# A change to a kernel

A Trainium2 kernel in Tile for eight cores. Each change is traced through the code before it is run; then its result is given, and at the end why.

## The inputs

From the reference program:

~~~python
kernel_name = 'mk_adaln_d1_jaxref_r8_065c93'
~~~

The reference program's inputs, by name, type and shape, before any split over the cores:

~~~text
L0_attn_hidden_states: bfloat16 [4, 1024, 128]
L0_attn_q_a: bfloat16 [16, 128, 64]
L0_attn_q_b: bfloat16 [16, 64, 8]
L0_attn_k_a: bfloat16 [16, 128, 64]
L0_attn_k_b: bfloat16 [16, 64, 8]
L0_attn_v_w: bfloat16 [128, 128]
L0_attn_v_b: bfloat16 [128]
L0_attn_o_w: bfloat16 [128, 128]
L0_attn_o_b: bfloat16 [128]
L0_ffn_gate_w: bfloat16 [128, 8]
L0_ffn_bias: bfloat16 [8]
L0_ffn_up_w: bfloat16 [8, 128, 512]
L0_ffn_up_b: bfloat16 [8, 512]
L0_ffn_down_w: bfloat16 [8, 512, 128]
L0_ffn_down_b: bfloat16 [8, 128]
L0_ffn_sw_up: bfloat16 [128, 512]
L0_ffn_sb_up: bfloat16 [512]
L0_ffn_sw_down: bfloat16 [512, 128]
L0_ffn_sb_down: bfloat16 [128]
L0_c: bfloat16 [4, 128]
L0_wmod: bfloat16 [128, 768]
~~~

## The kernel

This version passes the check below.

~~~python
import numpy as np
import concourse.bass as bass
import concourse.tile as tile
from concourse import mybir
BF = mybir.dt.bfloat16
F32 = mybir.dt.float32
I32 = mybir.dt.int32
AF = mybir.ActivationFunctionType
OP = mybir.AluOpType
AX = mybir.AxisListType
ET = mybir.EngineType
P = 128
H = 16
NE = 8
SCALE = float(1.0 / np.sqrt(8.0))
def input_shard_spec():
    return {
        "L0_attn_hidden_states": (("core_a", "core_b"), None, None),
        "L0_c": (("core_a", "core_b"), None),
    }
def bank_kinds(hf):
    kinds = []
    if hf == 1:
        for s in range(4):
            for jp in range(2):
                kinds.append([(s, 2 * jp, 2, 0, 256, 0, False)])
    b = 4 * hf
    for jp in range(2):
        kinds.append([(b, 2 * jp, 2, 0, 256, 0, True)])
    for jp in range(2):
        kinds.append([(b + 1, 2 * jp, 2, 64, 192, 0, True), (b + 3, 2 * jp, 2, 192, 64, 384, True)])
    kinds.append([(b + 2, 0, 4, 128, 128, 0, True)])
    return kinds
def kernel(tc, ins, outs):
    nc = tc.nc
    I = {k[3:]: v for k, v in ins.items()}
    out = outs[0]
    pid = nc.partition_id()
    par = nc.snap(pid % 2, min_val=0, max_val=1)
    mask_np = np.zeros((2, P, 64), np.float32)
    for c in range(2):
        for j in range(64):
            mask_np[c, : 4 * (j // 2) + 2 * c + j % 2 + 1, j] = 1.0
    mask_d = nc.inline_tensor(mask_np, name="maskc")
    with (
        tc.tile_pool(name="const", bufs=1) as cp,
        tc.tile_pool(name="work", bufs=2) as wp,
        tc.tile_pool(name="pt", bufs=4) as ptp,
        tc.tile_pool(name="small", bufs=4) as sp,
        tc.tile_pool(name="ps3", bufs=1, space=bass.MemoryType.PSUM) as ps3,
        tc.tile_pool(name="ps2", bufs=1, space=bass.MemoryType.PSUM) as ps2,
        tc.tile_pool(name="psY", bufs=2, space=bass.MemoryType.PSUM) as psY,
        tc.tile_pool(name="psM", bufs=1, space=bass.MemoryType.PSUM) as psM,
    ):
        def t3():
            return ps3.tile([P, 3, 512], F32, name="S3", tag="S3")
        def t2():
            return ps2.tile([P, 2, 512], F32, name="S2", tag="S2")
        def tY():
            return psY.tile([P, 512], F32, name="Y", tag="Y")
        def tM(shape=(P, 512), dt=F32):
            return psM.tile(list(shape), dt, name="M", tag="M")
        x_sb = cp.tile([P, 2, 4, P], BF, name="x_sb")
        xv = I["attn_hidden_states"][0].rearrange("(f p i) d -> f p i d", f=2, i=4)
        nc.sync.dma_start(out=x_sb[:, 0], in_=xv[0])
        c_col = cp.tile([P, 1], BF, name="c_col")
        nc.scalar.dma_start(out=c_col[:], in_=I["c"].rearrange("o k -> k o"))
        wmod = cp.tile([P, 768], BF, name="wmod")
        nc.scalar.dma_start(out=wmod[:], in_=I["wmod"][:, :])
        qa = cp.tile([P, H, 64], BF, name="qa")
        ka = cp.tile([P, H, 64], BF, name="ka")
        nc.sync.dma_start(out=ka[:], in_=I["attn_k_a"].rearrange("h d r -> d h r"))
        qb = cp.tile([P, 8, 16], BF, name="qb")
        kb = cp.tile([P, 8, 16], BF, name="kb")
        nc.vector.memset(kb[:], 0.0)
        nc.vector.memset(qb[:], 0.0)
        for (t_, nm) in ((kb, "attn_k_b"), (qb, "attn_q_b")):
            v_ = I[nm].rearrange("(p two) r e -> two r p e", two=2)
            for h2 in range(2):
                nc.gpsimd.dma_start(out=t_[64 * h2:64 * h2 + 64, :, 8 * h2:8 * h2 + 8], in_=v_[h2])
        nc.sync.dma_start(out=qa[:], in_=I["attn_q_a"].rearrange("h d r -> d h r"))
        ident = cp.tile([P, P], BF, name="ident")
        nc.gpsimd.memset(ident[:], 0.0)
        nc.gpsimd.affine_select(out=ident[:], in_=ident[:], compare_op=OP.not_equal, fill=1.0, base=0, pattern=[[-1, P]], channel_multiplier=1)
        vaug = [cp.tile([P, 4, H, 32], BF, name=f"vaug{f}") for f in range(2)]
        nc.gpsimd.memset(vaug[0][:], 1.0)
        vw = cp.tile([P, P], BF, name="vw")
        nc.sync.dma_start(out=vw[:], in_=I["attn_v_w"][:, :])
        mask = cp.tile([P, 64], BF, name="mask")
        nc.gpsimd.dma_start(out=mask[:], in_=mask_d[bass.ds(par, 1)].rearrange("o p j -> p (o j)"))
        nc.gpsimd.memset(vaug[1][:], 1.0)
        nc.sync.dma_start(out=x_sb[:, 1], in_=xv[1])
        ow = cp.tile([P, P], BF, name="ow")
        nc.sync.dma_start(out=ow[:], in_=I["attn_o_w"][:, :])
        vb_col = cp.tile([P, 1], BF, name="vb_col")
        nc.sync.dma_start(out=vb_col[:], in_=I["attn_v_b"].rearrange("(k o) -> k o", o=1))
        ob_col = cp.tile([P, 1], BF, name="ob_col")
        nc.sync.dma_start(out=ob_col[:], in_=I["attn_o_b"].rearrange("(k o) -> k o", o=1))
        gate_w = cp.tile([P, NE], BF, name="gate_w")
        nc.sync.dma_start(out=gate_w[:], in_=I["ffn_gate_w"][:, :])
        gbias_row = cp.tile([1, NE], BF, name="gbias_row")
        nc.sync.dma_start(out=gbias_row[:], in_=I["ffn_bias"].rearrange("(o e) -> o e", o=1))
        upw = cp.tile([P, NE + 1, 512], BF, name="upw")
        dnw = cp.tile([P, NE + 1, 4, P], BF, name="dnw")
        nc.sync.dma_start(out=upw[:, NE], in_=I["ffn_sw_up"][:, :])
        nc.sync.dma_start(out=dnw[:, NE], in_=I["ffn_sw_down"].rearrange("(p c) d -> p c d", c=4))
        upb = cp.tile([P, NE + 1, 4], BF, name="upb")
        nc.sync.dma_start(out=upb[:, 0:NE], in_=I["ffn_up_b"].rearrange("e (p c) -> p e c", c=4))
        nc.sync.dma_start(out=upb[:, NE], in_=I["ffn_sb_up"].rearrange("(p c) -> p c", c=4))
        dnb = cp.tile([1, NE + 1, 2, P], BF, name="dnb")
        for i in range(2):
            nc.sync.dma_start(out=dnb[:, 0:NE, i], in_=I["ffn_down_b"].rearrange("(o e) d -> o e d", o=1))
            nc.sync.dma_start(out=dnb[:, NE, i], in_=I["ffn_sb_down"].rearrange("(o d) -> o d", o=1))
        for e in range(0, NE, 2):
            nc.sync.dma_start(out=upw[:, e:e + 2], in_=I["ffn_up_w"][e:e + 2].rearrange("e d i -> d e i"))
            nc.sync.dma_start(out=dnw[:, e:e + 2], in_=I["ffn_down_w"][e:e + 2].rearrange("e (p c) d -> p e c d", c=4))
        ones = cp.tile([P, P], BF, name="ones")
        nc.vector.memset(ones[:], 1.0)
        silu = sp.tile([P, 1], F32, name="silu")
        nc.scalar.activation(silu[:], c_col[:], AF.Tanh, scale=0.5)
        nc.vector.tensor_scalar(silu[:], silu[:], 0.5, 0.5, OP.mult, OP.add)
        nc.vector.tensor_tensor(silu[:], silu[:], c_col[:], OP.mult)
        silu3 = cp.tile([P, 3], BF, name="silu3")
        for k in range(3):
            nc.vector.tensor_copy(silu3[:, k:k + 1], silu[:])
            if k < 2:
                nc.vector.tensor_tensor(silu[:], silu[:], silu3[:, k:k + 1], OP.subtract)
        mod_ps = tY()
        for k in range(6):
            nc.tensor.matmul(mod_ps[:, 3 * k:3 * k + 3], wmod[:, 128 * k:128 * k + 128], silu3[:], start=True, stop=True)
        mod = cp.tile([P, 6], F32, name="mod")
        nc.vector.tensor_reduce(mod[:], mod_ps[:, 0:18].rearrange("p (k t) -> p k t", t=3), AX.X, OP.add)
        cap1 = cp.tile([P, 2], F32, name="cap1")
        nc.vector.tensor_scalar_add(cap1[:], mod[:, 1:5:3], 1.0)
        def rsqrt(v, n):
            y = sp.tile([P, n], F32, name="rsq")
            t = sp.tile([P, n], F32, name="rsqt")
            nc.vector.tensor_scalar(y[:].bitcast(I32), v.bitcast(I32), 1, -1, OP.logical_shift_right, OP.bitwise_xor)
            nc.vector.tensor_scalar_add_int(y[:].bitcast(I32), y[:].bitcast(I32), 0x5F3759DF + 1)
            for _ in range(3):
                nc.vector.scalar_tensor_tensor(t[:], y[:], -0.5, y[:], OP.mult, OP.mult)
                nc.vector.tensor_tensor(t[:], t[:], v, OP.mult)
                nc.vector.scalar_tensor_tensor(y[:], t[:], 1.5, y[:], OP.add, OP.mult)
            return y
        def layernorm(src, n, dst):
            mv = sp.tile([P, n, 2], F32, name="mv")
            for s in range(n):
                st = sp.tile([P, 6], F32, name="st")
                nc.vector.bn_stats(st[:], src[:, s])
                nc.vector.bn_aggr(mv[:, s], st[:])
            ve = sp.tile([P, n], F32, name="ve")
            nc.vector.tensor_scalar_add(ve[:], mv[:, :, 1], 1e-5)
            r = rsqrt(ve[:], n)
            for s in range(n):
                nc.vector.tensor_scalar(dst[:, s], src[:, s], mv[:, s, 0:1], r[:, s:s + 1], OP.subtract, OP.mult)
        Wk = cp.tile([P, P], BF, name="Wk")
        Wq = cp.tile([P, 4, P], BF, name="Wq")
        nc.vector.memset(Wq[:], 0.0)
        def combine(a_, b_, pt, which):
            tp = pt.bitcast(BF) if False else pt
            for pr in range(8):
                nc.tensor.transpose(tp[:, pr], a_[:, 2 * pr:2 * pr + 2].rearrange("d h r -> d (h r)"), ident[:])
            aT = wp.tile([P, 8, P], BF, name="aT")
            nc.vector.tensor_copy(aT[:], tp[:])
            w_ps = tY()
            for pr in range(8):
                nc.tensor.matmul(w_ps[:, 16 * pr:16 * pr + 16], aT[:, pr], b_[:, pr], start=True, stop=True)
            if which == "k":
                nc.vector.tensor_copy(Wk[:], w_ps[:, 0:P])
            else:
                for j in range(4):
                    nc.vector.tensor_copy(
                        Wq[:, j].rearrange("d (i jj e) -> d i jj e", i=4, jj=4)[:, :, j],
                        w_ps[:, 0:P].rearrange("d (i jj e) -> d i jj e", i=4, jj=4)[:, :, j],
                    )
        hT = cp.tile([P, 1024], BF, name="hT")
        kT = [cp.tile([P, 512], BF, name=f"kT{f}") for f in range(2)]
        qT = [cp.tile([P, 4, 256], BF, name=f"qT{f}") for f in range(2)]
        vwT = cp.tile([P, P], BF, name="vwT")
        def prep(f):
            xh = cp.tile([P, 4, P], BF, name=f"xh{f}")
            layernorm(x_sb[:, f], 4, xh)
            yield
            tp = tM((P, 4, P), BF)
            for s in range(4):
                nc.tensor.transpose(tp[:, s], xh[:, s], ident[:])
            nc.vector.tensor_scalar(
                hT[:, 512 * f:512 * f + 512].rearrange("d (p i) -> d i p", i=4),
                tp[:], cap1[:, 0:1], mod[:, 0:1], OP.mult, OP.add)
            yield
            ps = tM()
            nc.tensor.matmul(ps[:], Wk[:], hT[:, 512 * f:512 * f + 512], start=True, stop=True)
            nc.vector.tensor_copy(kT[f][:], ps[:])
            yield
            own = hT[:, 512 * f:512 * f + 512].rearrange("d (p c i) -> d c p i", c=2, i=2)
            for jp in range(2):
                ps = tM()
                for jj in range(2):
                    nc.tensor.matmul(ps[:, 256 * jj:256 * jj + 256], Wq[:, 2 * jp + jj], own[:, bass.ds(par, 1)].rearrange("d c p i -> d (c p) i"), start=True, stop=True)
                nc.vector.tensor_copy(qT[f][:, 2 * jp:2 * jp + 2].rearrange("p j q -> p (j q)"), ps[:])
                yield
            ps = tM()
            for s in range(4):
                nc.tensor.matmul(ps[:, 128 * s:128 * s + 128], hT[:, 512 * f + 128 * s:512 * f + 128 * s + 128], vwT[:], start=True, stop=True)
            nc.vector.tensor_copy(vaug[f][:, :, :, 0:8], ps[:].rearrange("p (s h e) -> p s h e", s=4, h=H))
            yield
        p0 = prep(0)
        next(p0)
        combine(ka, kb, ps3.tile([P, 8, P], BF, name="tpk", tag="S3"), "k")
        combine(qa, qb, ps2.tile([P, 8, P], BF, name="tpq", tag="S2"), "q")
        tv = tY()
        tvb = psY.tile([P, P], BF, name="tvb", tag="Y")
        nc.tensor.transpose(tvb[:], vw[:], ident[:])
        nc.vector.tensor_copy(vwT[:], tvb[:])
        for _ in p0:
            pass
        gg = cp.tile([P, 2], F32, name="gg")
        owgT = cp.tile([P, P], BF, name="owgT")
        brow = cp.tile([1, 2, P], BF, name="brow")
        gb_bc = cp.tile([P, P], F32, name="gb_bc")
        def late_consts():
            sgn = sp.tile([P, 2], F32, name="sgn")
            m2 = mod[:, 2:6:3]
            nc.vector.scalar_tensor_tensor(gg[:], m2, -1.0, m2, OP.mult, OP.max)
            nc.vector.tensor_scalar(sgn[:], m2, 0.0, 2.0, OP.is_ge, OP.mult)
            nc.vector.tensor_scalar_add(sgn[:], sgn[:], -1.0)
            nc.vector.scalar_tensor_tensor(gg[:], gg[:], 0.25, sgn[:], OP.max, OP.mult)
            owg = cp.tile([P, P], BF, name="owg")
            nc.vector.tensor_scalar(owg[:], ow[:], gg[:, 0:1], None, OP.mult)
            obg = cp.tile([P, 1], BF, name="obg")
            nc.vector.tensor_tensor(obg[:], ob_col[:], gg[:, 0:1], OP.mult)
            dgb = cp.tile([P, P], BF, name="dgb")
            nc.vector.tensor_scalar(dgb[:], ident[:], gg[:, 1:2], None, OP.mult)
            tp = tM((P, P), BF)
            nc.tensor.transpose(tp[:], owg[:], ident[:])
            nc.vector.tensor_copy(owgT[:], tp[:])
            yield
            ps = tM()
            nc.tensor.matmul(ps[0:1, 0:P], vb_col[:], owgT[:], start=True, stop=False)
            nc.tensor.matmul(ps[0:1, 0:P], obg[:], ident[:], start=False, stop=True)
            nc.vector.tensor_copy(brow[:, 0], ps[0:1, 0:P])
            nc.vector.tensor_copy(brow[:, 1], ps[0:1, 0:P])
            yield
            ps = tM()
            nc.tensor.matmul(ps[:, 0:P], ones[:], dgb[:], start=True, stop=True)
            nc.vector.tensor_copy(gb_bc[:], ps[:, 0:P])
            yield
        Zall = cp.tile([P, 2, 2, H], F32, name="Zall")
        x1 = [cp.tile([P, 2, P], F32, name=f"x1{f}") for f in range(2)]
        h2T = [cp.tile([P, 2, P], BF, name=f"h2T{f}") for f in range(2)]
        wgt = [cp.tile([P, 2, NE], F32, name=f"wgt{f}") for f in range(2)]
        Ytiles = {}
        def chain(f):
            yT = wp.tile([P, 4, 256], BF, name="yT")
            for jp in range(2):
                nc.vector.tensor_copy(yT[:, 2 * jp:2 * jp + 2].rearrange("p j q -> p (j q)"), Ytiles[f][jp][:])
            yield
            yn = tM((P, 2, 4, P), BF)
            for i2 in range(2):
                for j in range(4):
                    nc.tensor.transpose(yn[:, i2, j], yT[:, j, i2:256:2], ident[:])
            ynr = yn[:].rearrange("p t j (i e) -> p t j i e", e=32)
            Z = Zall[:, f].rearrange("p t (i j) -> p t j i", j=4)
            rz = sp.tile([P, 2, 4, 4], F32, name="rz")
            ynat = wp.tile([P, 2, H, 8], BF, name="ynat")
            for t in range(2):
                nc.vector.tensor_copy(Z[:, t], ynr[:, t, :, :, 8])
                nc.vector.reciprocal(rz[:, t], Z[:, t])
                nc.vector.tensor_tensor(
                    ynat[:, t].rearrange("p (i j) e -> p j i e", j=4), ynr[:, t, :, :, 0:8],
                    rz[:, t].unsqueeze(3).to_broadcast([P, 4, 4, 8]), OP.mult)
            yield
            tp = tM((P, 2, P), BF)
            for t in range(2):
                nc.tensor.transpose(tp[:, t], ynat[:, t].rearrange("p h e -> p (h e)"), ident[:])
            ynT = wp.tile([P, 2, P], BF, name="ynT")
            nc.vector.tensor_copy(ynT[:], tp[:])
            yield
            o_ps = tM()
            nc.tensor.matmul(o_ps[:, 0:256], ones[0:1, :], brow[:].rearrange("o i d -> o (i d)"), start=True, stop=False, skip_group_check=True)
            for t in range(2):
                nc.tensor.matmul(o_ps[:, 128 * t:128 * t + 128], ynT[:, t], owgT[:], start=False, stop=(t == 1), skip_group_check=True)
            nc.vector.tensor_tensor(
                x1[f][:], o_ps[:, 0:256].rearrange("p (i d) -> p i d", i=2),
                x_sb[:, f].rearrange("p (c i) d -> p c i d", c=2)[:, bass.ds(par, 1)].rearrange("p c i d -> p (c i) d"), OP.add)
            xh2 = wp.tile([P, 2, P], BF, name="xh2")
            layernorm(x1[f], 2, xh2)
            yield
            tp = tM((P, 2, P), BF)
            for t in range(2):
                nc.tensor.transpose(tp[:, t], xh2[:, t], ident[:])
            nc.vector.tensor_scalar(h2T[f][:], tp[:], cap1[:, 1:2], mod[:, 3:4], OP.mult, OP.add)
            yield
            g_ps = tM()
            for t in range(2):
                nc.tensor.matmul(g_ps[:, 8 * t:8 * t + 8], h2T[f][:, t], gate_w[:], start=True, stop=False)
                nc.tensor.matmul(g_ps[:, 8 * t:8 * t + 8], ones[0:1, :], gbias_row[:], start=False, stop=True)
            sc = sp.tile([P, 2, NE], F32, name="sc")
            nc.scalar.activation(sc[:], g_ps[:, 0:16].rearrange("p (i e) -> p i e", i=2), AF.Tanh, scale=0.5)
            nc.vector.tensor_scalar(sc[:], sc[:], 0.5, 0.5, OP.mult, OP.add)
            m8 = sp.tile([P, 2, 8], F32, name="m8")
            for t in range(2):
                nc.vector.max(m8[:, t], sc[:, t])
            den = sp.tile([P, 2], F32, name="den")
            nc.vector.scalar_tensor_tensor(den[:], m8[:, :, 0], 1e-6, m8[:, :, 1], OP.add, OP.add)
            nc.vector.reciprocal(den[:], den[:])
            for t in range(2):
                nc.vector.scalar_tensor_tensor(wgt[f][:, t], sc[:, t], m8[:, t, 1:2], sc[:, t], OP.is_ge, OP.mult)
            nc.vector.tensor_tensor(wgt[f][:], wgt[f][:], den[:].unsqueeze(2).to_broadcast([P, 2, NE]), OP.mult)
            yield
        banks = [(f, kind, i) for f in range(2) for kind in bank_kinds(f) for i in range(4)]
        groups = []
        pos = 0
        while pos < len(banks):
            n = 3 if len(groups) % 2 == 0 else 2
            groups.append(banks[pos:pos + n])
            pos += n
        pts = {}
        def qk(g):
            grp = groups[g]
            S = t3() if g % 2 == 0 else t2()
            for pc in range(2):
                for b, (f, kind, i) in enumerate(grp):
                    if pc < len(kind):
                        s, j0, nj, q0, n, off, _ = kind[pc]
                        nc.tensor.matmul(
                            S[:, b, off:off + nj * n],
                            kT[s // 4][32 * i:32 * i + 32, 128 * (s % 4):128 * (s % 4) + 128],
                            qT[f][32 * i:32 * i + 32, j0:j0 + nj, q0:q0 + n],
                            start=True, stop=True)
            nb = len(grp)
            PT = ptp.tile([P, 3, 512], BF, name="PT")
            nc.scalar.activation(PT[:, 0:nb], S[:, 0:nb], AF.Exp, scale=SCALE)
            b = 0
            while b < nb:
                geo = [p[2:] for p in grp[b][1]]
                e = b + 1
                while e < nb and [p[2:] for p in grp[e][1]] == geo:
                    e += 1
                for (s, j0, nj, q0, n, off, diag) in grp[b][1]:
                    if diag:
                        v = PT[:, b:e, off:off + nj * n].rearrange("p b (j n) -> p b j n", n=n)[:, :, :, 0:64]
                        nc.vector.tensor_tensor(v, v, mask[:].unsqueeze(1).unsqueeze(1).to_broadcast([P, e - b, nj, 64]), OP.mult)
                b = e
            pts[g] = PT
        def pv(g):
            grp = groups[g]
            PT = pts.pop(g)
            for pc in range(2):
                for jj in range(4):
                    for b, (f, kind, i) in enumerate(grp):
                        if pc < len(kind) and jj < kind[pc][2]:
                            s, j0, nj, q0, n, off, _ = kind[pc]
                            j = j0 + jj
                            if f not in Ytiles:
                                Ytiles[f] = [tY(), tY()]
                            nc.tensor.matmul(
                                Ytiles[f][j // 2][32 * i:32 * i + 32, 256 * (j % 2) + q0:256 * (j % 2) + q0 + n],
                                vaug[s // 4][:, s % 4, 4 * i + j],
                                PT[:, b, off + jj * n:off + jj * n + n],
                                start=(s == 0 and j % 2 == 0), stop=False,
                                skip_group_check=True)
        def step(gens):
            while gens:
                try:
                    next(gens[0])
                    return
                except StopIteration:
                    gens.pop(0)
        n_a = 4 * len(bank_kinds(0))
        lastA = max(g for g, grp in enumerate(groups) if any(b[0] == 0 for b in grp))
        firstB = min(g for g, grp in enumerate(groups) if any(b[0] == 1 for b in grp))
        fill = [prep(1), late_consts()]
        acc = [cp.tile([P, 2, P], F32, name=f"acc{f}") for f in range(2)]
        mine = [cp.tile([P, 2, P], BF, name=f"mine{f}") for f in range(2)]
        every = [cp.tile([P, 8, 256], BF, name=f"every{f}") for f in range(2)]
        def expert(f, e, k):
            h2f = h2T[f][:].rearrange("d i t -> d (i t)")
            U = (t3() if k % 2 == 0 else t2())
            hact = wp.tile([P, 4, 256], BF, name="hact")
            for c in range(4):
                u = U[:, c // 2, 256 * (c % 2):256 * (c % 2) + 256]
                nc.tensor.matmul(u, upw[:, e, c:512:4], h2f, start=True, stop=True)
                nc.scalar.activation(hact[:, c], u, AF.Gelu, bias=upb[:, e, c:c + 1])
            return hact
        def expert_down(f, e, hact):
            d_ps = tY()
            nc.tensor.matmul(d_ps[:, 0:256], ones[0:1, :], dnb[:, e].rearrange("o i d -> o (i d)"), start=True, stop=False, skip_group_check=True)
            for c in range(4):
                for t in range(2):
                    nc.tensor.matmul(d_ps[:, 128 * t:128 * t + 128], hact[:, c, 128 * t:128 * t + 128], dnw[:, e, c], start=False, stop=(c == 3 and t == 1), skip_group_check=True)
            if e == NE:
                nc.vector.tensor_copy(acc[f][:], d_ps[:, 0:256].rearrange("p (i d) -> p i d", i=2))
            else:
                for t in range(2):
                    nc.vector.scalar_tensor_tensor(acc[f][:, t], d_ps[:, 128 * t:128 * t + 128], wgt[f][:, t, e:e + 1], acc[f][:, t], OP.mult, OP.add)
        def finish_half(f):
            mx = sp.tile([P, 2], F32, name="mx")
            nc.vector.tensor_reduce(mx[:], acc[f][:], AX.X, OP.max, apply_absolute_value=True)
            nc.vector.tensor_scalar_add(mx[:], mx[:], 1e-5)
            nc.vector.reciprocal(mx[:], mx[:])
            for t in range(2):
                nc.vector.scalar_tensor_tensor(acc[f][:, t], acc[f][:, t], mx[:, t:t + 1], gb_bc[:], OP.mult, OP.mult)
            nc.vector.tensor_tensor(mine[f][:], acc[f][:], x1[f][:], OP.add)
            with tc.collective(replica_groups=[list(range(8))], shared_outs=[every[f][:]], sems=1) as cc:
                (recv,) = cc.sems
                cc.remote_dma_broadcast_einops(every[f][:], mine[f][:].rearrange("p i d -> p (i d)"), remote_sem=recv, repeat="R p f -> S p R f")
                cc.wait_inc(recv, 16, acquire=[every[f][:]])
            nc.sync.dma_start(
                out=out.rearrange("b (f p c i) d -> f p b (c i d)", f=2, c=2, i=2)[f],
                in_=every[f][:].rearrange("p (b c) x -> p b (c x)", c=2))
        with tc.manual_schedule(engines={ET.PE}):
            qk(0)
            qk(1)
            for g in range(len(groups)):
                if g + 2 == firstB:
                    while fill:
                        step(fill)
                if g + 2 < len(groups):
                    qk(g + 2)
                pv(g)
                if g == lastA:
                    fill.append(chain(0))
                    step(fill)
                elif g > 0:
                    step(fill)
            while fill:
                step(fill)
            fill = [chain(1)]
            step(fill)
            order = [NE] + list(range(NE))
            pend = None
            for f in range(2):
                for k, e in enumerate(order):
                    ha = expert(f, e, k)
                    if pend is not None:
                        expert_down(*pend)
                        if pend[0] == 0 and f == 1:
                            finish_half(0)
                    pend = (f, e, ha)
                    step(fill)
                while fill:
                    step(fill)
            expert_down(*pend)
        finish_half(1)
~~~

## The check

Each version is built for the chip and then run in the instruction-level simulator with its race detector on. The run must end, and the outputs must be finite and agree with the reference within bounds. A version can fail by a data race, a semaphore race, a deadlock, NaN or inf, wrong values, a read of memory that it has not written, or a refusal by the build. The simulator fills memory that was never written with NaN and refuses most reads of bytes that still belong to an earlier tile. Tile gives a tile its slot at its first write; tiles of one tag take their slots in the order in which the code first writes them, while other ready work may be reordered; a deadlock over slots is found when the kernel is built. The race detector takes semaphore waits and drains, with what follows from them, as order. Queue order serves between TensorE's matmuls and transposes, except in the row-tile case below; on another engine it does not order a compute instruction's write after an earlier compute instruction's read, whatever the distance. It also counts as data races, when nothing orders them, two engines on one PSUM bank and 32-partition quadrant, reads included; two matmuls from different row tiles of one tiling mode into one bank and quadrant; and two Pool instructions in which different Q7 cores both read or both write the same 16 partitions, the cores being counted from each operand's start partition. A wait on an engine's compute instruction covers its earlier compute instructions. Most reads of SBUF or PSUM bytes last written under another tensor's name are refused, padding included.

## Change 1, to the kernel above

~~~diff
--- before.py
+++ after.py
@@ -47,48 +47,44 @@
         tc.tile_pool(name="work", bufs=2) as wp,
         tc.tile_pool(name="pt", bufs=4) as ptp,
         tc.tile_pool(name="small", bufs=4) as sp,
-        tc.tile_pool(name="ps3", bufs=1, space=bass.MemoryType.PSUM) as ps3,
-        tc.tile_pool(name="ps2", bufs=1, space=bass.MemoryType.PSUM) as ps2,
-        tc.tile_pool(name="psY", bufs=2, space=bass.MemoryType.PSUM) as psY,
-        tc.tile_pool(name="psM", bufs=1, space=bass.MemoryType.PSUM) as psM,
+        tc.tile_pool(name="ps", bufs=1, space=bass.MemoryType.PSUM) as ps,
     ):
+        def bank(b, shape=(P, 512), dt=F32, nb=1):
+            return ps.tile(list(shape), dt, name=f"b{b}", offset=2048 * b, bufs=1, tag=f"b{b}_{nb}")
         def t3():
-            return ps3.tile([P, 3, 512], F32, name="S3", tag="S3")
+            return bank(0, (P, 3, 512), nb=3)
         def t2():
-            return ps2.tile([P, 2, 512], F32, name="S2", tag="S2")
-        def tY():
-            return psY.tile([P, 512], F32, name="Y", tag="Y")
+            return bank(3, (P, 2, 512), nb=2)
         def tM(shape=(P, 512), dt=F32):
-            return psM.tile(list(shape), dt, name="M", tag="M")
+            return bank(7, shape, dt)
+        ms = tc.manual_schedule(engines={ET.PE, ET.DVE, ET.Activation})
+        ms.__enter__()
+        ident = cp.tile([P, P], BF, name="ident")
+        nc.gpsimd.memset(ident[:], 0.0)
+        nc.gpsimd.affine_select(out=ident[:], in_=ident[:], compare_op=OP.not_equal, fill=1.0, base=0, pattern=[[-1, P]], channel_multiplier=1)
         x_sb = cp.tile([P, 2, 4, P], BF, name="x_sb")
         xv = I["attn_hidden_states"][0].rearrange("(f p i) d -> f p i d", f=2, i=4)
         nc.sync.dma_start(out=x_sb[:, 0], in_=xv[0])
         c_col = cp.tile([P, 1], BF, name="c_col")
         nc.scalar.dma_start(out=c_col[:], in_=I["c"].rearrange("o k -> k o"))
+        ka = cp.tile([P, 8, P], BF, name="ka")
+        nc.sync.dma_start(out=ka[:], in_=I["attn_k_a"].rearrange("h (a i t) r -> (h a) i (t r)", i=8, t=2))
         wmod = cp.tile([P, 768], BF, name="wmod")
         nc.scalar.dma_start(out=wmod[:], in_=I["wmod"][:, :])
-        qa = cp.tile([P, H, 64], BF, name="qa")
-        ka = cp.tile([P, H, 64], BF, name="ka")
-        nc.sync.dma_start(out=ka[:], in_=I["attn_k_a"].rearrange("h d r -> d h r"))
-        qb = cp.tile([P, 8, 16], BF, name="qb")
-        kb = cp.tile([P, 8, 16], BF, name="kb")
-        nc.vector.memset(kb[:], 0.0)
-        nc.vector.memset(qb[:], 0.0)
+        qa = cp.tile([P, 8, P], BF, name="qa")
+        nc.sync.dma_start(out=qa[:], in_=I["attn_q_a"].rearrange("h (a i t) r -> (h a) i (t r)", i=8, t=2))
+        qb = cp.tile([P, H, 8], BF, name="qb")
+        kb = cp.tile([P, H, 8], BF, name="kb")
         for (t_, nm) in ((kb, "attn_k_b"), (qb, "attn_q_b")):
-            v_ = I[nm].rearrange("(p two) r e -> two r p e", two=2)
             for h2 in range(2):
-                nc.gpsimd.dma_start(out=t_[64 * h2:64 * h2 + 64, :, 8 * h2:8 * h2 + 8], in_=v_[h2])
-        nc.sync.dma_start(out=qa[:], in_=I["attn_q_a"].rearrange("h d r -> d h r"))
-        ident = cp.tile([P, P], BF, name="ident")
-        nc.gpsimd.memset(ident[:], 0.0)
-        nc.gpsimd.affine_select(out=ident[:], in_=ident[:], compare_op=OP.not_equal, fill=1.0, base=0, pattern=[[-1, P]], channel_multiplier=1)
+                nc.gpsimd.dma_start(out=t_[64 * h2:64 * h2 + 64], in_=I[nm].rearrange("h r e -> r h e"))
         vaug = [cp.tile([P, 4, H, 32], BF, name=f"vaug{f}") for f in range(2)]
         nc.gpsimd.memset(vaug[0][:], 1.0)
-        vw = cp.tile([P, P], BF, name="vw")
-        nc.sync.dma_start(out=vw[:], in_=I["attn_v_w"][:, :])
         mask = cp.tile([P, 64], BF, name="mask")
         nc.gpsimd.dma_start(out=mask[:], in_=mask_d[bass.ds(par, 1)].rearrange("o p j -> p (o j)"))
         nc.gpsimd.memset(vaug[1][:], 1.0)
+        vw = cp.tile([P, P], BF, name="vw")
+        nc.sync.dma_start(out=vw[:], in_=I["attn_v_w"][:, :])
         nc.sync.dma_start(out=x_sb[:, 1], in_=xv[1])
         ow = cp.tile([P, P], BF, name="ow")
         nc.sync.dma_start(out=ow[:], in_=I["attn_o_w"][:, :])
@@ -116,6 +112,35 @@
             nc.sync.dma_start(out=dnw[:, e:e + 2], in_=I["ffn_down_w"][e:e + 2].rearrange("e (p c) d -> p e c d", c=4))
         ones = cp.tile([P, P], BF, name="ones")
         nc.vector.memset(ones[:], 1.0)
+        Wk = cp.tile([P, P], BF, name="Wk")
+        Wq = cp.tile([P, 4, P], BF, name="Wq")
+        nc.vector.memset(Wq[:], 0.0)
+        def rsqrt(v, n):
+            y = sp.tile([P, n], F32, name="rsq")
+            t = sp.tile([P, n], F32, name="rsqt")
+            nc.vector.tensor_scalar(y[:].bitcast(I32), v.bitcast(I32), 1, -1, OP.logical_shift_right, OP.bitwise_xor)
+            nc.vector.tensor_scalar_add_int(y[:].bitcast(I32), y[:].bitcast(I32), 0x5F3759DF + 1)
+            for _ in range(2):
+                nc.vector.scalar_tensor_tensor(t[:], y[:], -0.5, y[:], OP.mult, OP.mult)
+                nc.vector.tensor_tensor(t[:], t[:], v, OP.mult)
+                nc.vector.scalar_tensor_tensor(y[:], t[:], 1.5, y[:], OP.add, OP.mult)
+            return y
+        def layernorm(src, n, dst, split=False):
+            mv = sp.tile([P, n, 2], F32, name="mv")
+            sts = []
+            for s in range(n):
+                st = sp.tile([P, 6], F32, name="st")
+                nc.vector.bn_stats(st[:], src[:, s])
+                sts.append(st)
+            for s in range(n):
+                nc.vector.bn_aggr(mv[:, s], sts[s][:])
+            ve = sp.tile([P, n], F32, name="ve")
+            nc.vector.tensor_scalar_add(ve[:], mv[:, :, 1], 1e-5)
+            r = rsqrt(ve[:], n)
+            for s in range(n):
+                d_ = dst[:, s].rearrange("p (t a) -> p a t", t=2) if split else dst[:, s]
+                s_ = src[:, s].rearrange("p (a t) -> p a t", t=2) if split else src[:, s]
+                nc.vector.tensor_scalar(d_, s_, mv[:, s, 0:1], r[:, s:s + 1], OP.subtract, OP.mult)
         silu = sp.tile([P, 1], F32, name="silu")
         nc.scalar.activation(silu[:], c_col[:], AF.Tanh, scale=0.5)
         nc.vector.tensor_scalar(silu[:], silu[:], 0.5, 0.5, OP.mult, OP.add)
@@ -125,95 +150,99 @@
             nc.vector.tensor_copy(silu3[:, k:k + 1], silu[:])
             if k < 2:
                 nc.vector.tensor_tensor(silu[:], silu[:], silu3[:, k:k + 1], OP.subtract)
-        mod_ps = tY()
+        mod_ps = bank(5)
         for k in range(6):
-            nc.tensor.matmul(mod_ps[:, 3 * k:3 * k + 3], wmod[:, 128 * k:128 * k + 128], silu3[:], start=True, stop=True)
+            w = wmod[:, 128 * k:128 * k + 128]
+            if k < 2:
+                for t in range(2):
+                    nc.tensor.matmul(mod_ps[64 * t:64 * t + 64, 3 * k:3 * k + 3], w[:, t:128:2], silu3[:], start=True, stop=True)
+            else:
+                nc.tensor.matmul(mod_ps[:, 3 * k:3 * k + 3], w, silu3[:], start=True, stop=True)
         mod = cp.tile([P, 6], F32, name="mod")
-        nc.vector.tensor_reduce(mod[:], mod_ps[:, 0:18].rearrange("p (k t) -> p k t", t=3), AX.X, OP.add)
         cap1 = cp.tile([P, 2], F32, name="cap1")
-        nc.vector.tensor_scalar_add(cap1[:], mod[:, 1:5:3], 1.0)
-        def rsqrt(v, n):
-            y = sp.tile([P, n], F32, name="rsq")
-            t = sp.tile([P, n], F32, name="rsqt")
-            nc.vector.tensor_scalar(y[:].bitcast(I32), v.bitcast(I32), 1, -1, OP.logical_shift_right, OP.bitwise_xor)
-            nc.vector.tensor_scalar_add_int(y[:].bitcast(I32), y[:].bitcast(I32), 0x5F3759DF + 1)
-            for _ in range(3):
-                nc.vector.scalar_tensor_tensor(t[:], y[:], -0.5, y[:], OP.mult, OP.mult)
-                nc.vector.tensor_tensor(t[:], t[:], v, OP.mult)
-                nc.vector.scalar_tensor_tensor(y[:], t[:], 1.5, y[:], OP.add, OP.mult)
-            return y
-        def layernorm(src, n, dst):
-            mv = sp.tile([P, n, 2], F32, name="mv")
-            for s in range(n):
-                st = sp.tile([P, 6], F32, name="st")
-                nc.vector.bn_stats(st[:], src[:, s])
-                nc.vector.bn_aggr(mv[:, s], st[:])
-            ve = sp.tile([P, n], F32, name="ve")
-            nc.vector.tensor_scalar_add(ve[:], mv[:, :, 1], 1e-5)
-            r = rsqrt(ve[:], n)
-            for s in range(n):
-                nc.vector.tensor_scalar(dst[:, s], src[:, s], mv[:, s, 0:1], r[:, s:s + 1], OP.subtract, OP.mult)
-        Wk = cp.tile([P, P], BF, name="Wk")
-        Wq = cp.tile([P, 4, P], BF, name="Wq")
-        nc.vector.memset(Wq[:], 0.0)
-        def combine(a_, b_, pt, which):
-            tp = pt.bitcast(BF) if False else pt
-            for pr in range(8):
-                nc.tensor.transpose(tp[:, pr], a_[:, 2 * pr:2 * pr + 2].rearrange("d h r -> d (h r)"), ident[:])
-            aT = wp.tile([P, 8, P], BF, name="aT")
-            nc.vector.tensor_copy(aT[:], tp[:])
-            w_ps = tY()
-            for pr in range(8):
-                nc.tensor.matmul(w_ps[:, 16 * pr:16 * pr + 16], aT[:, pr], b_[:, pr], start=True, stop=True)
-            if which == "k":
-                nc.vector.tensor_copy(Wk[:], w_ps[:, 0:P])
-            else:
-                for j in range(4):
-                    nc.vector.tensor_copy(
-                        Wq[:, j].rearrange("d (i jj e) -> d i jj e", i=4, jj=4)[:, :, j],
-                        w_ps[:, 0:P].rearrange("d (i jj e) -> d i jj e", i=4, jj=4)[:, :, j],
-                    )
         hT = cp.tile([P, 1024], BF, name="hT")
         kT = [cp.tile([P, 512], BF, name=f"kT{f}") for f in range(2)]
         qT = [cp.tile([P, 4, 256], BF, name=f"qT{f}") for f in range(2)]
         vwT = cp.tile([P, P], BF, name="vwT")
-        def prep(f):
-            xh = cp.tile([P, 4, P], BF, name=f"xh{f}")
-            layernorm(x_sb[:, f], 4, xh)
-            yield
-            tp = tM((P, 4, P), BF)
+        xh = [cp.tile([P, 4, P], BF, name=f"xh{f}") for f in range(2)]
+        def to_hT(f, tp, eng):
             for s in range(4):
-                nc.tensor.transpose(tp[:, s], xh[:, s], ident[:])
-            nc.vector.tensor_scalar(
-                hT[:, 512 * f:512 * f + 512].rearrange("d (p i) -> d i p", i=4),
-                tp[:], cap1[:, 0:1], mod[:, 0:1], OP.mult, OP.add)
-            yield
-            ps = tM()
-            nc.tensor.matmul(ps[:], Wk[:], hT[:, 512 * f:512 * f + 512], start=True, stop=True)
-            nc.vector.tensor_copy(kT[f][:], ps[:])
-            yield
+                nc.tensor.transpose(tp[:, s], xh[f][:, s], ident[:])
+            dst = hT[:, 512 * f:512 * f + 512].rearrange("d (p i) -> d i p", i=4)
+            if eng == "act":
+                nc.scalar.activation(dst, tp[:], AF.Identity, bias=mod[:, 0:1], scale=cap1[:, 0:1])
+            else:
+                nc.vector.tensor_scalar(dst, tp[:], cap1[:, 0:1], mod[:, 0:1], OP.mult, OP.add)
+        def copy(eng, dst, src):
+            if eng == "act":
+                nc.scalar.copy(dst, src)
+            else:
+                nc.vector.tensor_copy(dst, src)
+        def to_kT(f, pt, eng):
+            nc.tensor.matmul(pt[:], Wk[:], hT[:, 512 * f:512 * f + 512], start=True, stop=True)
+            copy(eng, kT[f][:], pt[:])
+        def to_qT(f, jp, pt, eng):
             own = hT[:, 512 * f:512 * f + 512].rearrange("d (p c i) -> d c p i", c=2, i=2)
-            for jp in range(2):
-                ps = tM()
-                for jj in range(2):
-                    nc.tensor.matmul(ps[:, 256 * jj:256 * jj + 256], Wq[:, 2 * jp + jj], own[:, bass.ds(par, 1)].rearrange("d c p i -> d (c p) i"), start=True, stop=True)
-                nc.vector.tensor_copy(qT[f][:, 2 * jp:2 * jp + 2].rearrange("p j q -> p (j q)"), ps[:])
-                yield
-            ps = tM()
+            for jj in range(2):
+                nc.tensor.matmul(pt[:, 256 * jj:256 * jj + 256], Wq[:, 2 * jp + jj], own[:, bass.ds(par, 1)].rearrange("d c p i -> d (c p) i"), start=True, stop=True)
+            copy(eng, qT[f][:, 2 * jp:2 * jp + 2].rearrange("p j q -> p (j q)"), pt[:])
+        def to_v(f, pt, eng):
             for s in range(4):
-                nc.tensor.matmul(ps[:, 128 * s:128 * s + 128], hT[:, 512 * f + 128 * s:512 * f + 128 * s + 128], vwT[:], start=True, stop=True)
-            nc.vector.tensor_copy(vaug[f][:, :, :, 0:8], ps[:].rearrange("p (s h e) -> p s h e", s=4, h=H))
-            yield
-        p0 = prep(0)
-        next(p0)
-        combine(ka, kb, ps3.tile([P, 8, P], BF, name="tpk", tag="S3"), "k")
-        combine(qa, qb, ps2.tile([P, 8, P], BF, name="tpq", tag="S2"), "q")
-        tv = tY()
-        tvb = psY.tile([P, P], BF, name="tvb", tag="Y")
-        nc.tensor.transpose(tvb[:], vw[:], ident[:])
+                nc.tensor.matmul(pt[:, 128 * s:128 * s + 128], hT[:, 512 * f + 128 * s:512 * f + 128 * s + 128], vwT[:], start=True, stop=True)
+            copy(eng, vaug[f][:, :, :, 0:8], pt[:].rearrange("p (s h e) -> p s h e", s=4, h=H))
+        def low_rank_T(a_, pt, eng):
+            for i in range(8):
+                nc.tensor.transpose(pt[:, i], a_[:, i], ident[:])
+            aT = wp.tile([P, P, 8], BF, name="aT")
+            copy(eng, aT[:].rearrange("r m i -> r i m"), pt[:])
+            return aT
+        def combine(aT, b_, pt):
+            for h in range(H):
+                for t in range(2):
+                    nc.tensor.matmul(
+                        pt[64 * t:64 * t + 64, 8 * h:8 * h + 8],
+                        aT[64 * t:64 * t + 64, 8 * h:8 * h + 8].rearrange("r a i -> r (a i)"),
+                        b_[64 * t:64 * t + 64, h], start=True, stop=True)
+        layernorm(x_sb[:, 0], 4, xh[0], split=True)
+        nc.vector.tensor_reduce(mod[:], mod_ps[:, 0:18].rearrange("p (k t) -> p k t", t=3), AX.X, OP.add)
+        nc.vector.tensor_scalar_add(cap1[:], mod[:, 1:5:3], 1.0)
+        aTk = low_rank_T(ka, bank(0, (P, 8, P), BF), "act")
+        wk_ps = bank(2)
+        combine(aTk, kb, wk_ps)
+        nc.vector.tensor_copy(Wk[:], wk_ps[:, 0:P])
+        aTq = low_rank_T(qa, bank(1, (P, 8, P), BF), "act")
+        to_hT(0, bank(6, (P, 4, P), BF), "dve")
+        wq_ps = bank(3)
+        combine(aTq, qb, wq_ps)
+        for j in range(4):
+            nc.vector.tensor_copy(
+                Wq[:, j].rearrange("d (i jj e) -> d i jj e", i=4, jj=4)[:, :, j],
+                wq_ps[:, 0:P].rearrange("d (i jj e) -> d i jj e", i=4, jj=4)[:, :, j],
+            )
+        to_kT(0, bank(7), "act")
+        to_qT(0, 0, bank(5), "dve")
+        to_qT(0, 1, bank(6), "act")
+        tvb = bank(4, (P, P), BF)
+        for t in range(2):
+            nc.tensor.transpose(tvb[64 * t:64 * t + 64], vw[:, t:128:2], ident[:])
         nc.vector.tensor_copy(vwT[:], tvb[:])
-        for _ in p0:
-            pass
+        def prep1():
+            to_v(0, bank(7), "dve")
+            yield
+            layernorm(x_sb[:, 1], 4, xh[1], split=True)
+            yield
+            yield
+            to_hT(1, tM((P, 4, P), BF), "dve")
+            yield
+            to_qT(1, 0, tM(), "dve")
+            yield
+            to_qT(1, 1, tM(), "dve")
+            yield
+        def prep1b():
+            to_kT(1, tM(), "dve")
+            yield
+            to_v(1, tM(), "dve")
+            yield
         gg = cp.tile([P, 2], F32, name="gg")
         owgT = cp.tile([P, P], BF, name="owgT")
         brow = cp.tile([1, 2, P], BF, name="brow")
@@ -331,6 +360,10 @@
             nb = len(grp)
             PT = ptp.tile([P, 3, 512], BF, name="PT")
             nc.scalar.activation(PT[:, 0:nb], S[:, 0:nb], AF.Exp, scale=SCALE)
+            pts[g] = PT
+        def masks(g):
+            grp = groups[g]
+            PT, nb = pts[g], len(groups[g])
             b = 0
             while b < nb:
                 geo = [p[2:] for p in grp[b][1]]
@@ -342,7 +375,6 @@
                         v = PT[:, b:e, off:off + nj * n].rearrange("p b (j n) -> p b j n", n=n)[:, :, :, 0:64]
                         nc.vector.tensor_tensor(v, v, mask[:].unsqueeze(1).unsqueeze(1).to_broadcast([P, e - b, nj, 64]), OP.mult)
                 b = e
-            pts[g] = PT
         def pv(g):
             grp = groups[g]
             PT = pts.pop(g)
@@ -353,7 +385,7 @@
                             s, j0, nj, q0, n, off, _ = kind[pc]
                             j = j0 + jj
                             if f not in Ytiles:
-                                Ytiles[f] = [tY(), tY()]
+                                Ytiles[f] = [bank(5), bank(6)]
                             nc.tensor.matmul(
                                 Ytiles[f][j // 2][32 * i:32 * i + 32, 256 * (j % 2) + q0:256 * (j % 2) + q0 + n],
                                 vaug[s // 4][:, s % 4, 4 * i + j],
@@ -370,21 +402,25 @@
         n_a = 4 * len(bank_kinds(0))
         lastA = max(g for g, grp in enumerate(groups) if any(b[0] == 0 for b in grp))
         firstB = min(g for g, grp in enumerate(groups) if any(b[0] == 1 for b in grp))
-        fill = [prep(1), late_consts()]
+        fill = [prep1(), prep1b(), late_consts()]
         acc = [cp.tile([P, 2, P], F32, name=f"acc{f}") for f in range(2)]
         mine = [cp.tile([P, 2, P], BF, name=f"mine{f}") for f in range(2)]
         every = [cp.tile([P, 8, 256], BF, name=f"every{f}") for f in range(2)]
+        ndown = [0]
         def expert(f, e, k):
             h2f = h2T[f][:].rearrange("d i t -> d (i t)")
-            U = (t3() if k % 2 == 0 else t2())
             hact = wp.tile([P, 4, 256], BF, name="hact")
-            for c in range(4):
-                u = U[:, c // 2, 256 * (c % 2):256 * (c % 2) + 256]
-                nc.tensor.matmul(u, upw[:, e, c:512:4], h2f, start=True, stop=True)
-                nc.scalar.activation(hact[:, c], u, AF.Gelu, bias=upb[:, e, c:c + 1])
+            for c2 in range(2):
+                U = bank((2 * k + c2) % 5, (P, 2, 256))
+                for c1 in range(2):
+                    nc.tensor.matmul(U[:, c1], upw[:, e, 2 * c2 + c1:512:4], h2f, start=True, stop=True)
+                for c1 in range(2):
+                    c = 2 * c2 + c1
+                    nc.scalar.activation(hact[:, c], U[:, c1], AF.Gelu, bias=upb[:, e, c:c + 1])
             return hact
         def expert_down(f, e, hact):
-            d_ps = tY()
+            d_ps = bank(5 + ndown[0] % 2)
+            ndown[0] += 1
             nc.tensor.matmul(d_ps[:, 0:256], ones[0:1, :], dnb[:, e].rearrange("o i d -> o (i d)"), start=True, stop=False, skip_group_check=True)
             for c in range(4):
                 for t in range(2):
@@ -409,37 +445,40 @@
             nc.sync.dma_start(
                 out=out.rearrange("b (f p c i) d -> f p b (c i d)", f=2, c=2, i=2)[f],
                 in_=every[f][:].rearrange("p (b c) x -> p b (c x)", c=2))
-        with tc.manual_schedule(engines={ET.PE}):
-            qk(0)
-            qk(1)
-            for g in range(len(groups)):
-                if g + 2 == firstB:
-                    while fill:
-                        step(fill)
-                if g + 2 < len(groups):
-                    qk(g + 2)
-                pv(g)
-                if g == lastA:
-                    fill.append(chain(0))
+        for g in range(2):
+            qk(g)
+        masks(0)
+        for g in range(len(groups)):
+            if g + 2 == firstB:
+                while len(fill) > 2:
                     step(fill)
-                elif g > 0:
-                    step(fill)
+            if g + 2 < len(groups):
+                qk(g + 2)
+            if g + 1 < len(groups):
+                masks(g + 1)
+            pv(g)
+            if g == lastA:
+                fill.append(chain(0))
+            step(fill)
+        while fill:
+            step(fill)
+        fill = [chain(1)]
+        step(fill)
+        order = [NE] + list(range(NE))
+        pend = None
+        k = 0
+        for f in range(2):
+            for e in order:
+                ha = expert(f, e, k)
+                k += 1
+                if pend is not None:
+                    expert_down(*pend)
+                    if pend[:2] == (0, NE - 1):
+                        finish_half(0)
+                pend = (f, e, ha)
+                step(fill)
             while fill:
                 step(fill)
-            fill = [chain(1)]
-            step(fill)
-            order = [NE] + list(range(NE))
-            pend = None
-            for f in range(2):
-                for k, e in enumerate(order):
-                    ha = expert(f, e, k)
-                    if pend is not None:
-                        expert_down(*pend)
-                        if pend[0] == 0 and f == 1:
-                            finish_half(0)
-                    pend = (f, e, ha)
-                    step(fill)
-                while fill:
-                    step(fill)
-            expert_down(*pend)
+        expert_down(*pend)
         finish_half(1)
+        ms.__exit__(None, None, None)
~~~

### Trace

1. The hunks in order.
 - Pools: four PSUM pools become one pool `ps`, with `bank(b, ...)` placing tiles at `offset=2048*b`, `bufs=1`, tag `b{b}_{nb}`. S3 covers banks 0-2, S2 banks 3-4, Y banks 5-6, M bank 7.
 - `manual_schedule` now covers PE, DVE and Activation, entered by hand before the first tile and left after `finish_half(1)`.
 - Loads: `ka`, `qa` become [128, 8, 128]; `qb`, `kb` become [128, 16, 8], and their memsets go.
 - rsqrt takes two Newton rounds; layernorm gains `split`, with all `bn_stats` before `bn_aggr`.
 - `mod` columns 0, 1 are computed permuted; `combine` uses 64x64 tiles; `vw` is transposed by column parity.
 - prep is split into to_hT, to_kT, to_qT, to_v, prep1 and prep1b; masks is split from qk.
 - Experts use one bank per pair of chunks, and the down tiles alternate banks 5 and 6.

2. Low-rank layout. `attn_k_a` is h, d, r with d=(a i t), i=8, t=2, so a=8 for d=128. Partition (h a) has 16*8=128 rows, free (i, t, r) = 8*2*64, viewed [8, 128]. Transposing `a_[:, i]` gives partition (t r), free m=(h a). `aT` is [(t r), m, i]; `copy` writes through the view "r m i -> r i m", matching `pt` [P, 8, P]. Slice `8*h:8*h+8` gives (a i)=64 columns of head h. The matmul gives out[(a i), e] = sum over r for each t, at partition 64t+(a i). So Wk rows are ordered (t, a i), a parity split of d=2*(a i)+t. This is consistent.

3. Does every contraction against Wk see that order? `xh` with split writes `dst[:, s]` as "p (t a) -> p a t" from "p (a t) -> p a t", so column t*64+a holds d=2a+t. After transpose, hT rows are permuted alike. `mod` columns 0, 1 use `w[:, t:128:2]` into partitions 64t, the same order; columns 2 to 5 are natural. `cap1[:, 0:1]` comes from mod column 1, permuted; `cap1[:, 1:2]` from column 4, natural. `vwT`: transposing `vw[:, t:128:2]` (64 columns) gives 64 rows at 64t, the same. Layernorm in chain does not split, h2T natural. The order closes.

4. Slices: `kb` is [r, h, e]; both halves of 64 partitions are loaded, matching t. All 128 rows are written, so removing the memsets leaves no unwritten byte. The DMA from "h r e -> r h e" has runs of 8 elements and 64*16 descriptors, legal.

5. Are two row tiles writing one bank? In `combine`, t=0 uses SBUF rows 0-63 and writes PSUM partitions 0-63; t=1 uses rows 64-127 and writes 64-127. The row tiles differ, but the quadrants are {0,1} against {2,3}. The check counts row tiles only in one bank and quadrant, so these do not meet. `mod_ps` and `tvb` contract all 128 rows and have one row tile. Next, wk matmuls into bank 2 all have start=True: start clears bits of the bank and quadrants, and nothing accumulates. This closes.

6. Overlap of tags by offset. Tag `b0_1` (bank 0 single) and tag `b0_3` (banks 0-2) share bytes; so do `b1_1`, `b2_1` with `b0_3`, and `b3_1`, `b4_1` with `b3_2`. Whether the pool orders tiles of different tags at explicit offsets is the question. The `offset` argument's behaviour is not printed; explicit offsets with distinct tags suggest an allocator that tracks byte ranges and waits for release. The verdict cannot rest on a guess.

7. Slot order under three manually ordered engines. A tile released only by a later instruction on an engine that first waits on it would deadlock. Bank 5: `mod_ps` is written by PE; its reader `tensor_reduce` comes after layernorm on DVE; then `to_qT(0,0,bank(5))`, then Ytiles[0][0]. Bank 6: to_hT(0), to_qT(0,1), Ytiles. Bank 7: to_kT(0) with ACT, then to_v(0) in prep1. Bank 4: `tvb`, then t2 in `qk(1)`. Bank 3: `wq_ps`, then t2. Each reader is issued before the next first write. No cycle.

8. DVE order before reads. `tensor_reduce(mod...)` is written after the mod matmuls in program order. ACT's first work: Tanh for silu, then aTk copy. PE order: mod matmuls need silu3 (DVE, before layernorm). ident comes from gpsimd, unordered by the manual schedule but waited for. No cycle.

9. Main loop with `prep1`: to_v(0) must precede pv(0). Order: qk(0), qk(1), masks(0); g=0: qk(2), masks(1), pv(0), then `step(fill)`. The first step of prep1 runs `to_v(0, bank(7), "dve")`, which writes `vaug[0][:, :, :, 0:8]`. But pv(0) is issued before any step(fill), unless `g + 2 == firstB` at g=0.

10. Count for half 0. `bank_kinds(0)` has 2+2+1=5 kinds, so 20 banks. Groups are 3, 2, 3, 2, ...: 8 groups cover 20, so firstB=8 and lastA=7. The pre-drain occurs at g=6. So pv(0) reads `vaug[0]` before to_v(0) is traced.

11. What does that read return? `nc.gpsimd.memset(vaug[0][:], 1.0)` has written the whole tile, so the read is legal and finite: values 1.0. Dependencies follow program order, so pv(0) takes V=1 for its banks, and to_v(0) is a later WAR write. Group 0 holds kind (0, 0, 2, 0, 256, 0) for i=0,1,2, j=0,1, key tile s=0. Those heads' contribution from s=0 is a sum of weights instead of weighted V.

12. Is to_v(0) called elsewhere? Between `to_qT(0, 1, ...)` and the loop only the transpose to `tvb` and `copy` to vwT run. `for _ in p0: pass`, which used to drain the first half, is deleted. In the loop the diff shows `for g in range(2): qk(g)` and `masks(0)`, with no step. Thus the earliest to_v(0) is the step at the end of g=0, after pv(0).

13. Magnitude. For heads 4i+j, i in 0..2, j in 0,1, keys of s=0 are a large share for all early rows (s holds keys by i of 4 positions: hT columns 128s to 128s+127), wholly so for queries within tile 0. Attention output there becomes 1.0 rather than V. This passes through `ow`, scaled by gg of at least 0.25 magnitude, into x1 and out. Six heads of sixteen for queries 0-63 of each core take 8 columns of ones; with projection, the error depends on weight scale, and the check's bounds are not printed.

14. Remaining places. prep1's drain at g=6: `while len(fill) > 2` finishes prep1 only, giving qT[1] before qk(8). kT[1] and vaug[1] from prep1b are needed first when s>=4: half 1's first eight kinds use s=0..3, 32 banks, so groups 8 to about 20; the steps at g=6 onward run prep1b long before. late_consts precedes chain(0). Chain 0 has seven steps and ends before the loop's 72 banks in total 29 groups are spent, or the drain finishes it. Expert bank `(2*k+c2)%5` with PE writing and ACT reading cycles five banks; the Gelu of c1=0 follows both matmuls through one tile, so no bank clash. `finish_half(0)` now fires at pend (0, 8-1), after the last order entry; acc[0] is complete.

15. Weighing. The certain fault is pv(0) reading vaug[0] as ones, met on every schedule because trace order defines the dependency. It is finite and was written, so neither a NaN nor a refused read arises. The less certain doubts are the overlapping offsets and the unprinted builder. The forecast is wrong values, provided the bounds see six heads of early queries averaging ones.

Verdict before the run: it gives wrong values (chance of passing: 14 in 100).

### Result

The version deadlocked.

~~~text
concourse.bass_interp.DeadlockException: Deadlock detected!
Tile b5_610 (needed by I-612, InstMatmult from kernel.py::389) is waiting for a slot of tag 'b5_1' of pool 'ps' (bufs=1); all of that tag's slots are held by b5_409.
If the tiles on a line above must be live at the same time, raise bufs= for their tag or give some of them another tag.
If tiles on the same bytes must be live at the same time, give one of them other bytes, for example with offset= or a larger ring window.
Core 0, ins I-613, InstMatmult from kernel.py::389 deadlocked waiting for instruction I-612, InstMatmult from kernel.py::389 to start in instruction I-613
Core 0, ins I-614, InstMatmult from kernel.py::389 deadlocked waiting for instruction I-613, InstMatmult from kernel.py::389 to start in instruction I-614
Core 0, ins I-616, InstMatmult from kernel.py::389 deadlocked waiting for instruction I-614, InstMatmult from kernels/tile_own_b
~~~

## Why change 1 failed

Another version passed the same check. Against the failing version:

~~~diff
--- before.py
+++ after.py
@@ -227,8 +227,6 @@
             nc.tensor.transpose(tvb[64 * t:64 * t + 64], vw[:, t:128:2], ident[:])
         nc.vector.tensor_copy(vwT[:], tvb[:])
         def prep1():
-            to_v(0, bank(7), "dve")
-            yield
             layernorm(x_sb[:, 1], 4, xh[1], split=True)
             yield
             yield
@@ -447,6 +445,7 @@
                 in_=every[f][:].rearrange("p (b c) x -> p b (c x)", c=2))
         for g in range(2):
             qk(g)
+        to_v(0, bank(7), "dve")
         masks(0)
         for g in range(len(groups)):
             if g + 2 == firstB:
@@ -459,7 +458,9 @@
             pv(g)
             if g == lastA:
                 fill.append(chain(0))
-            step(fill)
+                next(fill[-1])
+            else:
+                step(fill)
         while fill:
             step(fill)
         fill = [chain(1)]
~~~

The message says that I-612, a `pv` matmul, needs `b5_610` (the slot of `Ytiles[1][0]`) while `b5_409` holds the only slot of `b5_1`. That is `Ytiles[0][0]`, the tile of that tag written just before `Ytiles[1][0]`. That slot is freed only by the last reader of the half-0 tile, the `yT` copy in `chain(0)`.

With `lastA` 7 and `firstB` 8, the drain `while len(fill) > 2` at g=6 pops `prep1` and takes `to_kT(1)`. The step at g=6 runs `to_v(1)`. At g=7 `fill.append(chain(0))` is followed by `step(fill)`, which advances `gens[0]`: `prep1b` is exhausted, so the first part of `late_consts` runs. `pv(8)` is then written before the `yT` copy, which comes only at g=10.

PE and DVE keep written order. The copy stands behind `late_consts` copies into `brow` and `gb_bc`, whose matmuls stand behind `pv(8)` on PE. That closes the cycle.

`next(fill[-1])` cures it: it runs the two `yT` copies at g=7, whatever stands ahead in `fill`. In the earlier passing kernel, `while fill: step(fill)` emptied the list at g=6, so `step(fill)` at `lastA` did reach `chain(0)`.

On a chip. The build stops while the instructions are being ordered, so no program exists and nothing reaches a chip.

The trace in hindsight. Step 7 is the miss. It lists bank 5 as "then Ytiles[0][0]", stops before `Ytiles[1]`, and concludes "Each reader is issued before the next first write. No cycle." Step 14 held the pieces ("`late_consts` precedes `chain(0)`") without asking where that leaves the `yT` copy relative to `pv(8)`. Stepping `fill` through g=6 to g=10 shows it.

Step 14 also says the drain runs `prep1` only; it takes `to_kT(1)` too. `chain` has six yields, not seven.

Steps 9 to 12 found a second real fault: `to_v(0)` came after `pv(0)`, which would read `vaug[0]` as ones (not run, since the build stopped first). The passing version does not have it: it calls `to_v(0, bank(7), "dve")` before the loop. Step 13's "queries 0-63" are the ones that would come out as pure ones; the pieces cover all 256 of the core's queries in the half, so the others would be wrong in part. Its "keys by i of 4 positions" is false: `hT` columns are in position order, so key tile s holds positions 128s to 128s+127 of the half.

To carry over. When a full drain of a generator list is weakened under a manual schedule, step the list by hand to the point where a single-slot tile is next written, and check that its old reader has been written by then on every in-order engine.
